# A change to a kernel

A Trainium2 kernel in raw Bass. Each change is traced through the code before it is run; then its result is given, and at the end why.

## The inputs

From the reference program:

~~~python
kernel_name = 'mk_decoder_preln_d1_seqx_r2_47a5e5'
~~~

The reference program's inputs, by name, type and shape:

~~~text
x: float32 [8, 224, 512]
ctx_512: float32 [8, 750, 256]
L0_attn_W_in: float32 [512, 2048]
L0_attn_conv_w: float32 [1024, 4]
L0_attn_conv_b: float32 [1024]
L0_attn_W_x: float32 [1024, 96]
L0_attn_W_dt: float32 [64, 1024]
L0_attn_b_dt: float32 [1024]
L0_attn_A_log: float32 [1024, 16]
L0_attn_D: float32 [1024]
L0_attn_W_out: float32 [1024, 512]
L0_xattn_Wq: float32 [512, 512]
L0_xattn_bq: float32 [512]
L0_xattn_Wk: float32 [256, 512]
L0_xattn_bk: float32 [512]
L0_xattn_Wv: float32 [256, 512]
L0_xattn_bv: float32 [512]
L0_xattn_Wo: float32 [512, 512]
L0_xattn_bo: float32 [512]
L0_ffn_rW1: float32 [512, 1024]
L0_ffn_rb1: float32 [1024]
L0_ffn_rW2: float32 [1024, 4]
L0_ffn_rb2: float32 [4]
L0_ffn_We1: float32 [4, 512, 2048]
L0_ffn_be1: float32 [4, 2048]
L0_ffn_We2: float32 [4, 2048, 512]
L0_ffn_be2: float32 [4, 512]
~~~

## The kernel

This version passes the check below. Parts that the changes do not touch are left out, as marked.

~~~python
from contextlib import ExitStack
import concourse.bass as bass
from concourse import mybir
F32 = mybir.dt.float32
F32R = mybir.dt.float32r
I32 = mybir.dt.int32
U32 = mybir.dt.uint32
ALU = mybir.AluOpType
ACT = mybir.ActivationFunctionType
AX = mybir.AxisListType
P = 128
EPS = 1e-5
B, L, DM = 8, 224, 512
T = B * L
TT = 112
NT = T // TT
KC = DM // P
# ... lines 18 to 44 left out
E, H = 4, 2048
# ... lines 46 to 49 left out
XS = (E * SLOTS // 512 + 1) * 512
def mamba_in(nc, x, W_in, conv_w, conv_b, W_x, W_dt, b_dt, ident_in, xb_d, z_d, dt_d, ut_d, bt_d, cs_d):
# ... lines 52 to 54 left out
    with ctx:
        def sb(name, shape, dt=F32):
            return ctx.enter_context(nc.sbuf_tensor("a_" + name, shape, dt))
        def sem(name):
            sems.append(nc.alloc_semaphore(name="a_" + name))
            return sems[-1]
        x_sb = sb("x", [TT, NT, DM])
        xn = sb("xn", [TT, 2, DM])
        xnTh, xnTl = sb("xnTh", [P, KC, T], F32R), sb("xnTl", [P, KC, T], F32R)
        st = sb("st", [TT, NT, 6])
        mv = sb("mv", [TT, NT, 2])
        rstd, shift = sb("rstd", [TT, NT]), sb("shift", [TT, NT])
# ... lines 67 to 87 left out
        bth, btl = (xn[:, i, 0:NT * NS] for i in range(2))
# ... lines 89 to 93 left out
        one_set, w_high, w_split, in_mm = sem("one_set"), sem("w_high"), sem("w_split"), sem("in_mm")
# ... lines 95 to 192 left out
        def _(pool):
# ... lines 194 to 198 left out
            def split_weights(n):
# ... lines 200 to 205 left out
                nc.gpsimd.tensor_tensor(winh[:, n % 2], raw, one[:].unsqueeze(2).to_broadcast([P, KC, P]), ALU.mult).then_inc(w_high, 1)
                pool.wait_ge(w_high, n + 1)
                nc.gpsimd.tensor_tensor(winl[:, n % 2], raw, winh[:, n % 2].bitcast(F32), ALU.subtract).then_inc(w_split, 1)
                if n + 2 < 2 * CC:
                    pool.wait_ge(w_split, n + 1)
                    load_weights(n + 2)
            def inputs(j):
                half, c, cols = item(j)
                pool.wait_ge(dt_done, j + 1)
                nc.gpsimd.tensor_tensor(xb[:, c, cols], xb[:, c, cols], steps[j % RING], ALU.mult).then_inc(u_done, 1)
# ... lines 216 to 226 left out
        def _(dve):
            nc.vector.memset(wdt[R:TT], 0.0).then_inc(wdt_zeroed, 1)
            nc.vector.memset(xpad[:, :, 0:TAPS - 1], 0.0).then_inc(pad_zeroed, 1)
            def statistics(g):
# ... lines 231 to 237 left out
                nc.vector.tensor_scalar(rstd[:, 4 * g:4 * g + 4], mv[:, 4 * g:4 * g + 4, 1], EPS, None, ALU.add).then_inc(var_done, 1)
            def deviations(g):
# ... lines 240 to 243 left out
                nc.vector.scalar_tensor_tensor(out=shift[:, 4 * g:4 * g + 4], in0=mv[:, 4 * g:4 * g + 4, 0], scalar=-1.0, in1=r,
                                               op0=ALU.mult, op1=ALU.mult).then_inc(shift_done, 1)
# ... lines 246 to 257 left out
            def convolution(n):
# ... lines 259 to 264 left out
                nc.vector.tensor_scalar(out, rows[:, :, 0:L], cw[:, c, 0:1], None, ALU.mult).then_inc(conv_step, 1)
                for k in range(1, TAPS):
                    dve.wait_ge(conv_step, (TAPS - 1) * n + k)
                    ins = nc.vector.scalar_tensor_tensor(out=out, in0=rows[:, :, k:k + L], scalar=cw[:, c, k:k + 1],
                                                         in1=out, op0=ALU.mult, op1=ALU.add)
                    ins.then_inc(conv_done if k == TAPS - 1 else conv_step, 1)
            dve.wait_ge(conv_loaded, 32)
            dve.wait_ge(xn_done, NT)
# ... lines 273 to 279 left out
            nc.vector.tensor_tensor(btl.bitcast(F32R), ps[0:TT, UT_BANK, 0:NT * NS], bth, ALU.subtract).then_inc(bt_split, 1)
            def softplus(j):
                dve.wait_ge(dt_mm, j + 1)
                dve.wait_ge(ln_done, j + 1)
                nc.vector.scalar_tensor_tensor(out=grouped(steps[j % RING]), in0=banks(DT_BANK), scalar=0.0, in1=grouped(steps[j % RING]),
                                               op0=ALU.max, op1=ALU.add).then_inc(dt_done, 1)
# ... lines 286 to 303 left out
        def _(act):
# ... lines 305 to 316 left out
            for i in range(NT):
# ... lines 318 to 325 left out
            high_rows(NT - 1)
# ... lines 327 to 372 left out
            nc.scalar.activation(bth.bitcast(F32R), ps[0:TT, UT_BANK, 0:NT * NS], ACT.Copy).then_inc(bt_high, 1)
# ... lines 374 to 392 left out
        def _(pe):
# ... lines 394 to 410 left out
            def gates(m):
                c, h = m // 2, m % 2
                pe.wait_ge(w_split, CC + c + 1)
# ... lines 414 to 423 left out
            def step_matmul(j, bank, done):
# ... lines 425 to 428 left out
                ins.then_inc(done, 1)
# ... lines 430 to 449 left out
            for g in range(G):
                pe.wait_ge(w_split, 1)
# ... lines 452 to 456 left out
            for c in range(1, CC):
                pe.wait_ge(w_split, c + 1)
# ... lines 459 to 476 left out
            for i in range(NT):
# ... lines 478 to 506 left out
def state_space(nc, A_log, D, ident_in, xb_d, z_d, dt_d, ut_d, bt_d, cs_d, y_d, ctxT_in, Wk, bk, Wv, kh_d, kl_d, v_d, xs_d):
# ... lines 508 to 510 left out
    with ctx:
        def sb(name, shape, dt=F32):
            return ctx.enter_context(nc.sbuf_tensor("s_" + name, shape, dt))
        def sem(name):
            return ctx.enter_context(nc.semaphore("s_" + name))
# ... lines 516 to 529 left out
        wk, wv, bkc = sb("wk", [P, CK, DM]), sb("wv", [P, CK, DM]), sb("bkc", [P, KC])
        cxT = sb("cxT", [P, 2, CK, CTX])
        kh, kl = sb("kh", [P, CTX], F32R), sb("kl", [P, CTX], F32R)
        v = sb("v", [CT, 2, DM])
# ... lines 534 to 541 left out
        y_stored, v_stored = ([sem(f"{n}{i}") for i in range(2)] for n in ("y_stored", "v_stored"))
# ... lines 543 to 558 left out
        def _(sp):
# ... lines 560 to 596 left out
            def store(u):
                sp.wait_ge(y_done, u + 1)
                sp.dma_start(cols(y_d, u), y[:, u % 2]).then_inc(y_stored[u % 2], 16)
# ... lines 600 to 610 left out
            def zero_rows(i):
                if i == 0:
                    sp.wait_ge(zero_set, 1)
                sp.dma_start(xs_d.rearrange("(a p r) d -> a p (r d)", p=P, r=2)[i], zero[:]).then_inc(zero_stored, 16)
# ... lines 615 to 652 left out
            for s in y_stored:
# ... lines 654 to 660 left out
        def _(pool):
            nc.gpsimd.memset(decay[:].rearrange("p a s n t -> p (a s n) t")[:, :, 0:2], 0.0).then_inc(edge_zeroed, 1)
            nc.gpsimd.memset(zero[:], 0.0).then_inc(zero_set, 1)
            for u in range(UNITS):
# ... lines 665 to 669 left out
                for k in range(NSEG):
                    pool.wait_ge(scan_done, NSEG * u + k + 1)
                    nc.gpsimd.tensor_tensor(hc[:, u % 2, k], h[:, u % 2, k, :, 2:SLOT], Cc[:, b % 2, k], ALU.mult).then_inc(hc_done, 1)
# ... lines 673 to 727 left out
        def _(dve):
# ... lines 729 to 732 left out
            for s in range(FA):
                at = diagonal(s)
                ins = nc.vector.tensor_scalar(diag[:, 0, at, :, s], bt[:, 0, at].bitcast(F32), mask[:, s:s + 1], None, ALU.mult)
            ins.then_inc(first_diag, 1)
            def low_keys(u):
# ... lines 738 to 743 left out
                nc.vector.scalar_tensor_tensor(out=kl[:].rearrange("p (a c) -> p a c", a=2), in0=kvps[:, :, 0:HALF],
                                               scalar=bkc[:, q:q + 1], in1=kh[:].bitcast(F32).rearrange("p (a c) -> p a c", a=2),
                                               op0=ALU.add, op1=ALU.subtract).then_inc(k_split, 1)
            def outputs(u):
# ... lines 748 to 750 left out
                nc.vector.scalar_tensor_tensor(out=acc, in0=late[:, u % 2, 0], scalar=Dv[:, u % CC:u % CC + 1],
                                               in1=acc, op0=ALU.mult, op1=ALU.add).then_inc(y1_done, 1)
                if u >= 2:
                    dve.wait_ge(y_stored[u % 2], 16 * (u // 2))
                dve.wait_ge(y1_done, u + 1)
                nc.vector.tensor_tensor(y[:, u % 2], acc, late[:, u % 2, 1], ALU.mult).then_inc(y_done, 1)
            for u in range(UNITS):
# ... lines 758 to 760 left out
                for k in range(NSEG):
# ... lines 762 to 767 left out
                    nc.vector.tensor_tensor_scan(h[:, u % 2, k].rearrange("p n t -> p (n t)"),
                                                 decay[:, u % 2, k].rearrange("p n t -> p (n t)"),
                                                 ub[:, s % 2, AT:AT + NS * SLOT], 0.0, ALU.mult, ALU.add).then_inc(scan_done, 1)
# ... lines 771 to 844 left out
def attention(nc, x, kh_d, kl_d, v_d, y_d, W_out, Wq, bq, bv, Wo, bo, rW1, rb1, rW2, rb2, ident_in,
# ... lines 846 to 854 left out
    with ctx:
        def sb(name, shape, dt=F32):
            return ctx.enter_context(nc.sbuf_tensor("t_" + name, shape, dt))
        def sem(name):
            return ctx.enter_context(nc.semaphore("t_" + name))
        ident = sb("ident", [P, P])
        wout, wq = sb("wout", [P, CC, DM]), sb("wq", [P, KC, DM])
        wo, rw1, rw2 = sb("wo", [P, KC, DM]), sb("rw1", [P, KC, RH]), sb("rw2", [P, RC, E])
        bqc, bvc, rb1c = sb("bqc", [P, KC]), sb("bvc", [P, KC]), sb("rb1c", [P, RC])
        bor, rb2r = sb("bor", [P, DM]), sb("rb2r", [P, E])
# ... lines 865 to 867 left out
        xt = sb("xt", [TT, 2, DM])
        xb = sb("xb", [TT, 2, 2, DM])
        k3 = sb("k3", [ROWS3 + 2, 2, 4, CTX], F32R)
        q3 = sb("q3", [ROWS3 + 2, 2, HEADS, L], F32R)
        v = sb("v", [CT, NC, DM])
        qh, ql = sb("qh", [P, 2, L], F32R), sb("ql", [P, 2, L], F32R)
        xn = [sb("xn1", [TT, 2, DM]), sb("xn2", [TT, 2, DM])]
# ... lines 875 to 882 left out
        lg = sb("lg", [TT, B, 2, E])
# ... lines 884 to 988 left out
        def _(pool):
            nc.gpsimd.memset(ones[:], 1.0).then_inc(ones_set, 1)
            def row_sum(g):
# ... lines 992 to 995 left out
                nc.gpsimd.tensor_tensor(part[:], p[:, 0:3], p[:, 3:6], ALU.add).then_inc(sum_step, 1)
                pool.wait_ge(sum_step, 2 * g + 1)
                nc.gpsimd.tensor_tensor(part[:, 0], part[:, 0], part[:, 1], ALU.add).then_inc(sum_step, 1)
# ... lines 999 to 1001 left out
                nc.gpsimd.tensor_tensor(rsum[:, g % PT], part[:, 0], part[:, 2], ALU.add).then_inc(sum_done, 1)
            def with_bias(b):
# ... lines 1004 to 1009 left out
                for u in range(2):
                    nc.gpsimd.tensor_tensor(xb[:, b % 2, u], xt[:, u], bor[0:TT], ALU.add).then_inc(x1b_done, 1)
# ... lines 1012 to 1017 left out
        def _(dve):
            def negative_max(s, u):
# ... lines 1020 to 1022 left out
                nc.vector.tensor_reduce(nmax[:, u, h:h + 1], ps[0:TT, 0:2, 0:EVEN], AX.XY, ALU.max, negate=True).then_inc(max_done, 1)
            def residual1(b, u):
                dve.wait_ge(x_loaded, 16 * (b + 1))
                dve.wait_ge(out_mm, 2 * b + u + 1)
                nc.vector.tensor_tensor(xt[:, u], ps[0:TT, (BANK5, BANK6)[u]], xt[:, u], ALU.add).then_inc(x1_done, 1)
            def residual2(b, u):
                dve.wait_ge(x1b_done, 2 * b + u + 1)
                dve.wait_ge(wo_mm, 2 * b + u + 1)
                nc.vector.tensor_tensor(xb[:, b % 2, u], ps[0:TT, (BANK6, BANK5)[u]], xb[:, b % 2, u], ALU.add).then_inc(x2_done, 1)
            def statistics(b, w):
# ... lines 1033 to 1040 left out
                nc.vector.tensor_scalar(rstd[:, w], mv[:, 2 * w:2 * w + 2, 1], EPS, None, ALU.add).then_inc(var[w], 1)
            def normalise(b, w):
# ... lines 1043 to 1050 left out
                for u in range(2):
                    nc.vector.tensor_scalar(xn[w][:, u], rows[:, u], mv[:, 2 * w + u, 0:1], rstd[:, w, u:u + 1],
                                            ALU.subtract, ALU.mult).then_inc(xn_done[w], 1)
            def low_queries(b, j):
# ... lines 1055 to 1058 left out
                nc.vector.scalar_tensor_tensor(out=ql[:, j % 2], in0=ps[:, BANK6, 0:L], scalar=bqc[:, j:j + 1],
                                               in1=qh[:, j % 2].bitcast(F32), op0=ALU.add, op1=ALU.subtract).then_inc(q_low, 1)
            def hidden(b, q, bank):
# ... lines 1062 to 1064 left out
                nc.vector.tensor_scalar(rh[:, q], ps[:, bank, 0:L], rb1c[:, q:q + 1], None, ALU.add).then_inc(rh_pre, 1)
            def logits(b):
                dve.wait_ge(lg_mm, 2 * b + 2)
                for u in range(2):
                    nc.vector.tensor_tensor(lg[:, b, u], ps[0:TT, BANK5, u * E:(u + 1) * E], rb2r[0:TT], ALU.add).then_inc(lg_done, 1)
            def outputs(J):
# ... lines 1071 to 1074 left out
                nc.vector.tensor_tensor(o[:], ps[:, PV_BANK, 0:L], rinv[:], ALU.mult).then_inc(o_read, 1)
# ... lines 1076 to 1078 left out
                nc.vector.tensor_scalar(oT[:, j], o[:], bvc[:, j:j + 1], None, ALU.add).then_inc(o_done, 1)
# ... lines 1080 to 1082 left out
            for r in range(4):
                nc.vector.tensor_scalar(k3[ROWS3:ROWS3 + 2, :, r], k3[ROWS3:ROWS3 + 2, :, r].bitcast(F32),
                                        onehot[ROWS3:ROWS3 + 2, r % 2:r % 2 + 1], None, ALU.add).then_inc(rows_set, 1)
# ... lines 1086 to 1175 left out
        def _(pe):
# ... lines 1177 to 1291 left out
            def logits(b):
                pe.wait_ge(rh_done, b + 1)
                pe.wait_ge(x1_done, 2 * batches(b + 4) - (b + 3 < B))
                for u in range(2):
                    for c in range(RC):
                        ins = nc.tensor.matmul(ps[0:TT, BANK5, u * E:(u + 1) * E], rh[:, c, u * TT:(u + 1) * TT], rw2[:, c],
                                               start=(c == 0), stop=(c == RC - 1))
                    ins.then_inc(lg_mm, 1)
            pe.wait_ge(first_loaded, 32)
            for it, sl, s in steps():
                a, c, last = it + 1, it - 1, it - 2
                if it == 0 and sl == 0:
                    pe.wait_ge(rest_loaded, 16 * N_REST)
                if among(s, STEPS):
                    scores(s, 0)
                if among(s - LAG, STEPS):
                    turned_scores(s - LAG)
                if among(a, B):
                    if sl < 4:
                        project(a, sl // 2, sl % 2)
                    if sl == 8:
                        for u in range(2):
                            turn_norm(a, 0, u)
                    if 9 <= sl < 9 + KC:
                        queries(a, sl - 9)
                if sl == 4 and among(last, B):
                    logits(last)
                if among(c, B):
                    if sl in (5, 6):
                        end_project(c, sl - 5)
                    if sl in (13, 14, 15):
                        hidden(c, {13: 4, 14: 6, 15: 7}[sl], BANK6)
                if among(s, STEPS):
                    scores(s, 1)
                if (s - PV_LAG) % 4 == 0 and among((s - PV_LAG) // 4, B * KC):
                    values((s - PV_LAG) // 4)
                if (s - SUM_LAG) % 4 == 0 and among((s - SUM_LAG) // 4, B * KC):
                    row_sums((s - SUM_LAG) // 4)
                if among(c, B):
                    if sl == 8:
                        for u in range(2):
                            turn_norm(c, 1, u)
                    if 9 <= sl < 14:
                        hidden(c, {9: 0, 10: 1, 11: 2, 12: 3, 13: 5}[sl], BANK5)
                if s % 2 == 0 and among((s - 2) // 2, STEPS // 2):
                    turn_max((s - 2) // 2)
def experts(nc, We1, be1, We2, be2, upper_in, ident_in, tile_starts_in, x2_d, xn_d, logits_d, xs_d, out):
    ctx = ExitStack()
    PAIRS = [(a, b) for a in range(E) for b in range(a + 1, E)]
    WG = 4
    CW = HC // WG
    GW = CW * P
    RING = 4
    AHEAD = 2
    HALVES = GT // P
    with ctx:
        def sb(name, shape, dt=F32):
            return ctx.enter_context(nc.sbuf_tensor("e_" + name, shape, dt))
        def sem(name):
            return ctx.enter_context(nc.semaphore("e_" + name))
        w1h, w1l = (sb(n, [P, WG, KC, GW], F32R) for n in ("w1h", "w1l"))
        w2h, w2l = (sb(n, [P, WG, CW, DM], F32R) for n in ("w2h", "w2l"))
        stage = sb("stage", [P, 4, 4, 512])
        b1, b2 = sb("b1", [P, E * HC]), sb("b2", [P, E, DM])
        ident, upper, ones = sb("ident", [P, P]), sb("upper", [TT, TT]), sb("ones", [TT, TT])
        one = sb("one", [P, 1])
        starts = sb("starts", [1, EG])
        lg, p, m, pm = (sb(n, [TT, NT, E]) for n in ("lg", "p", "m", "pm"))
        mx, total = sb("mx", [TT, NT]), sb("total", [TT, NT])
        ge = sb("ge", [TT, len(PAIRS), NT])
        r = sb("r", [TT, 2, NT])
        incl, slot, tmp, eq = (sb(n, [TT, NT, E]) for n in ("incl", "slot", "tmp", "eq"))
        choice = sb("choice", [TT, 2, NT])
        gate = sb("gate", [TT, 2, NT])
        index = sb("index", [TT, 2, NT], I32)
        taken = sb("taken", [1, E, EG])
        count = sb("count", [1, E])
        tiles = sb("tiles", [1, 2, E + 1])
        tiles_i = sb("tiles_i", [1, 2, E + 1], I32)
        xt = sb("xt", [P, HALVES, DM])
# ... lines 1372 to 1385 stand in the diff
        FIRST = {n: 1 + HC for n in ("h_mm", "h_done", "h_high", "h_split", "l2_mm")}
        def start(eng, names):
            for name in names.split():
                eng.sem_inc(S[name], FIRST.get(name, 1))
        def wait(eng, name, n):
            eng.wait_ge(S[name], n + FIRST.get(name, 1))
        block = ctx.enter_context(nc.Block())
        N_CONST = 3
        xs_v = xs_d.rearrange("(i h p) d -> i p h d", h=HALVES, p=P)
        out_v = out.rearrange("b (u p) d -> (b u) p d", p=TT)
        xn_v = xn_d.rearrange("(g b) p u d -> g p b u d", g=4)
        x2_v = x2_d.rearrange("(g b) p u d -> g p b u d", g=4)
        def weights(eng, n):
            e, g, second = n // (2 * WG), n % (2 * WG) // 2, n % 2
            src = We2[e].rearrange("(g c p) n -> g p c n", p=P, g=WG)[g] if second else \
                We1[e].rearrange("(k p) n -> p k n", p=P)[:, :, g * GW:(g + 1) * GW]
            eng.dma_start(stage[:, n % 4], src).then_inc(w_first[n % 4] if n < 8 else w_loaded[n % 4], 16)
        def wait_weights(eng, n):
            if n < 8:
                eng.wait_ge(w_first[n % 4], 16 * (n // 4 + 1))
            else:
                eng.wait_ge(w_loaded[n % 4], 16 * (n // 4 - 1))
        def wait_split(eng, n):
            if n < 4:
                eng.wait_ge(S["w_split_first"], n + 1)
            else:
                eng.wait_ge(S["w_split"], n + 1)
        def parts(n):
            g = n % (2 * WG) // 2
            return (w2h[:, g], w2l[:, g]) if n % 2 else (w1h[:, g], w1l[:, g])
        STEPS_TO_MASK = 5 + len(PAIRS) + E * (len(PAIRS) * 2 // E + 1)
        def counts(eng, e):
            return [eng.value_load(tiles_i[0:1, j, e:e + 1], min_val=0, max_val=E * EG) for j in range(2)]
        def expert_tiles(eng, e, first, body):
            taken_e, before = counts(eng, e)
            first(before + e)
            with eng.Fori(0, EG) as i:
                with eng.If(i < taken_e):
                    body(i, before + i, before + e + i)
        @block.sync
        def _(sp):
            start(sp, "lg_loaded consts x_loaded")
            sp.dma_start(lg[:].rearrange("p (b u) e -> p b u e", u=2), logits_d.rearrange("b p u e -> p b u e")).then_inc(S["lg_loaded"], 16)
            for dst, src in ((upper[:], upper_in), (starts[:], tile_starts_in)):
                sp.dma_start(dst, src).then_inc(S["lg_loaded"], 16)
            for dst, src in ((ident[:], ident_in), (b1[:], be1)):
                sp.dma_start(dst, src).then_inc(S["consts"], 16)
            for g in range(4):
                sp.dma_start(xn[g].rearrange("p (b u) d -> p b u d", u=2), xn_v[g]).then_inc(S["n_loaded"], 16)
            for n in range(4):
                weights(sp, n)
            for n in range(4, 8):
                sp.wait_ge(S["w_split_first"], n - 3)
                weights(sp, n)
            sp.dma_start(b2[:], be2.partition_broadcast(P)).then_inc(S["consts"], 16)
            wait(sp, "tiles_done", 1)
            sp.wait_ge(S["n_scattered"], 32 * NT)
            for e in range(E):
                def load(row, t):
# ... lines 1445 to 1455 stand in the diff
        def _(pool):
            start(pool, "ones_set waited")
            pool.sem_inc(S["w_split"], 4)
            nc.gpsimd.memset(ones[:], 1.0).then_inc(S["ones_set"], 1)
            nc.gpsimd.memset(one[:], 1.0).then_inc(S["ones_set"], 1)
            wait(pool, "ones_set", 2)
            def split(n):
                high, low = parts(n)
                wait_weights(pool, n)
                raw = stage[:, n % 4]
                if n >= 2 * WG:
                    nc.gpsimd.tensor_tensor(high, raw, one[:].unsqueeze(2).to_broadcast([P, 4, 512]), ALU.mult).then_inc(S["w_high"], 1)
                pool.wait_ge(S["w_high"], n + 1)
                nc.gpsimd.tensor_tensor(low, raw, high.bitcast(F32), ALU.subtract).then_inc(S["w_split"], 1)
                if n + 4 < 2 * WG * E:
                    pool.wait_ge(S["w_split"], n + 1)
                    weights(pool, n + 4)
            wait(pool, "slots_done", 2)
            pool.wait_ge(S["n_loaded"], 16 * 4)
            for i in range(NT):
                for k in range(2):
                    pool.indirect_dma_start(
                        out=xs_d, out_offset=bass.IndirectOffsetOnAxis(ap=index[:, k, i:i + 1], axis=0),
                        in_=xn[i // 4][:, i % 4], in_offset=None).then_inc(S["n_scattered"], 16)
            pool.wait_ge(S["n_scattered"], 32 * NT)
            for n in range(4, 2 * WG):
                split(n)
            wait(pool, "tiles_done", 1)
            for e in range(1, E):
                before = counts(pool, e)[1]
                for n in range(2 * WG * e, 2 * WG * (e + 1)):
                    g = n % (2 * WG) // 2
# ... lines 1488 to 1501 stand in the diff
            step = [0]
            def then(ins):
                step[0] += 1
                ins.then_inc(S["step"], 1)
                wait(dve, "step", step[0])
            def over_e(a):
                return a.unsqueeze(2).to_broadcast([TT, NT, E])
            v = nc.vector
            wait(dve, "lg_loaded", 48)
            then(v.tensor_reduce(mx[:], lg[:], AX.X, ALU.max))
            then(v.tensor_tensor(p[:], lg[:], over_e(mx[:]), ALU.subtract))
            wait(dve, "exped", 1)
            then(v.tensor_reduce(total[:], p[:], AX.X, ALU.add))
            then(v.reciprocal(total[:], total[:]))
            then(v.tensor_tensor(p[:], p[:], over_e(total[:]), ALU.mult))
            for n, (a, b) in enumerate(PAIRS):
                then(v.tensor_tensor(ge[:, n], p[:, :, a], p[:, :, b], ALU.is_ge))
            for e in range(E):
                lower = [n for n, (a, b) in enumerate(PAIRS) if b == e]
                higher = [n for n, (a, b) in enumerate(PAIRS) if a == e]
                terms = [(n, 1.0) for n in lower] + [(n, -1.0) for n in higher]
                then(v.tensor_scalar(r[:, 0], ge[:, terms[0][0]], terms[0][1], float(len(higher)), ALU.mult, ALU.add))
                for n, sign in terms[1:]:
                    then(v.scalar_tensor_tensor(out=r[:, 0], in0=ge[:, n], scalar=sign, in1=r[:, 0], op0=ALU.mult, op1=ALU.add))
                then(v.tensor_scalar(m[:, :, e], r[:, 0], 1.5, None, ALU.is_lt))
            then(v.tensor_tensor(pm[:], p[:], m[:], ALU.mult))
            wait(dve, "rank_mm", 1)
            for e in range(E):
                then(v.tensor_tensor_scan(incl[:, :, e], ones[:, 0:NT], ps[0:TT, 1, 0:NT * E].rearrange("p (i e) -> p i e", e=E)[:, :, e],
                                          0.0, ALU.mult, ALU.add))
            then(v.tensor_tensor(slot[:], incl[:], ps[0:TT, 1, 0:NT * E].rearrange("p (i e) -> p i e", e=E), ALU.subtract))
            then(v.tensor_tensor(slot[:], slot[:], ps[0:TT, 0, 0:NT * E].rearrange("p (i e) -> p i e", e=E), ALU.add))
            for e in range(E):
                then(v.tensor_scalar(slot[:, :, e], slot[:, :, e], float(e * SLOTS), None, ALU.add))
            FAR = float(E * SLOTS)
            then(v.tensor_scalar(tmp[:], slot[:], FAR, None, ALU.subtract))
            then(v.tensor_tensor(tmp[:], tmp[:], m[:], ALU.mult))
            then(v.tensor_reduce(choice[:, 0], tmp[:], AX.X, ALU.min))
            then(v.tensor_scalar(choice[:, 0], choice[:, 0], FAR, None, ALU.add))
            then(v.tensor_tensor(tmp[:], slot[:], m[:], ALU.mult))
            then(v.tensor_reduce(choice[:, 1], tmp[:], AX.X, ALU.max))
            for k in range(2):
                v.tensor_copy(index[:, k], choice[:, k]).then_inc(S["slots_done"], 1)
            for e in range(E):
                then(v.tensor_scalar(taken[:, e], starts[:], incl[0:1, NT - 1, e:e + 1], None, ALU.is_lt))
            then(v.tensor_reduce(count[:], taken[:], AX.X, ALU.add))
            then(v.memset(tiles[:], 0.0))
            then(v.tensor_copy(tiles[:, 0, 0:E], count[:]))
            for e in range(E):
                then(v.tensor_tensor(tiles[:, 1, e + 1:e + 2], tiles[:, 1, e:e + 1], count[:, e:e + 1], ALU.add))
            v.tensor_copy(tiles_i[:], tiles[:]).then_inc(S["tiles_done"], 1)
            for n in range(4):
                high, low = parts(n)
                wait_weights(dve, n)
                dve.wait_ge(S["w_high"], n + 1)
                v.tensor_tensor(low, stage[:, n % 4], high.bitcast(F32), ALU.subtract).then_inc(S["w_split_first"], 1)
# ... lines 1558 to 1564 stand in the diff
                def tokens(t):
                    for b in range(2):
                        wait(dve, "x_high", 2 * t + b + 1)
                        both = slice(2 * b, 2 * b + 2)
                        v.tensor_tensor(xTl[:, both].rearrange("p k t -> p (k t)"), ps[:, X_BANK + b],
                                        xTh[:, both].rearrange("p k t -> p (k t)").bitcast(F32), ALU.subtract).then_inc(S["x_split"], 1)
                def results(i, n, t):
                    for c in range(HC):
                        k = c % RING
                        wait(dve, "h_done", n * HC + c + 1)
                        v.tensor_tensor(hl[:, k], ps[:, H_BANK + k, 0:GT], hh[:, k].bitcast(F32), ALU.subtract).then_inc(S["h_split"], 1)
                    tokens(t + 1)
                    wait(dve, "l2_mm", n * HC + HC)
                    wait(dve, "y_stored", n * 16)
# ... lines 1579 to 1593 stand in the diff
            wait(act, "step", 2)
            nc.scalar.activation(p[:], p[:], ACT.Exp).then_inc(S["exped"], 1)
            for n in range(2 * WG):
                wait_weights(act, n)
                nc.scalar.activation(parts(n)[0], stage[:, n % 4], ACT.Copy).then_inc(S["w_high"], 1)
            wait(act, "consts", 16 * N_CONST)
            wait(act, "tiles_done", 1)
            for e in range(E):
                def tokens(t):
                    wait(act, "x_mm", t + 1)
                    for b in range(2):
                        nc.scalar.activation(xTh[:, 2 * b:2 * b + 2].rearrange("p k t -> p (k t)"), ps[:, X_BANK + b],
                                             ACT.Copy).then_inc(S["x_high"], 1)
                def hidden(i, n, t):
                    for c in range(HC):
                        wait(act, "h_mm", n * HC + c + 1)
                        wait(act, "l2_mm", n * HC + c - RING + 1)
                        hidden_in, bias = ps[:, H_BANK + c % RING, 0:GT], b1[:, e * HC + c:e * HC + c + 1]
                        nc.scalar.activation(hh[:, c % RING], hidden_in, ACT.Gelu, bias=bias).then_inc(S["h_high"], 1)
                        nc.scalar.activation(hidden_in, hidden_in, ACT.Gelu, bias=bias).then_inc(S["h_done"], 1)
                    tokens(t + 1)
                    wait(act, "y_done", 2 * n + 2)
# ... lines 1616 to 1622 stand in the diff
            start(pe, "rank_mm x_mm h_mm l2_mm")
            wait(pe, "lg_loaded", 48)
            wait(pe, "ones_set", 2)
            wait(pe, "step", STEPS_TO_MASK)
            for bank, w in ((0, upper), (1, ones)):
                ins = nc.tensor.matmul(ps[0:TT, bank, 0:NT * E], w[:], m[:].rearrange("p i e -> p (i e)"), start=True, stop=True)
            ins.then_inc(S["rank_mm"], 1)
            wait(pe, "consts", 16 * N_CONST)
            wait(pe, "tiles_done", 1)
            def products(out, stationary, moving, first, last):
                (sh, sl), (mh, ml) = stationary, moving
                nc.tensor.matmul(out, sh, mh, start=first, stop=False)
                nc.tensor.matmul(out, sh, ml, start=False, stop=False)
                return nc.tensor.matmul(out, sl, mh, start=False, stop=last)
            for e in range(E):
                def tokens(t):
                    pe.wait_ge(S["x_loaded"], 16 * t + 17)
                    wait(pe, "x_split", 2 * t)
                    for q in range(KC):
                        for s in range(HALVES):
                            at = (q % 2) * GT + s * P
                            ins = nc.tensor.transpose(ps[:, X_BANK + q // 2, at:at + P], xt[:, s, q * P:(q + 1) * P], ident[:])
                    ins.then_inc(S["x_mm"], 1)
                def tile(i, n, t):
                    wait(pe, "x_split", 2 * t + 2)
                    for step in range(HC + AHEAD):
                        if step < HC:
                            c = step
                            g, w = c // CW, slice(c % CW * P, c % CW * P + P)
                            if c % CW == 0:
                                wait_split(pe, 2 * WG * e + 2 * g)
                            wait(pe, "h_split", n * HC + c - RING + 1)
                            for q in range(KC):
                                ins = products(ps[:, H_BANK + c % RING, 0:GT], (w1h[:, g, q, w], w1l[:, g, q, w]),
                                               (xTh[:, q], xTl[:, q]), q == 0, q == KC - 1)
                            ins.then_inc(S["h_mm"], 1)
                        if step == HC - 1:
                            tokens(t + 1)
                        if step >= AHEAD:
                            c = step - AHEAD
                            g, k = c // CW, c % RING
                            if c % CW == 0:
                                wait_split(pe, 2 * WG * e + 2 * g + 1)
                            if c == 0:
                                wait(pe, "y_done", 2 * n)
                            wait(pe, "h_split", n * HC + c + 1)
                            for s in range(HALVES):
                                rows = slice(s * P, s * P + P)
                                ins = products(ps[:, Y_BANK + s], (hh[:, k, rows], hl[:, k, rows]),
                                               (w2h[:, g, c % CW], w2l[:, g, c % CW]), c == 0, c == HC - 1)
                            ins.then_inc(S["l2_mm"], 1)
                expert_tiles(pe, e, tokens, tile)
def decoder(nc, a, out):
    def scratch(name, shape):
        return nc.dram_tensor(name, shape, F32, kind="Internal").ap()
    xb_d, z_d, dt_d, y_d = (scratch(n, (CC, P, T)) for n in ("xb_d", "z_d", "dt_d", "y_d"))
    ut_d, bt_d = scratch("ut_d", (2, T + PAD, DI)), scratch("bt_d", (2, T + PAD, NS))
    cs_d = scratch("cs_d", (B, NSEG, NS, SEG))
    kh_d, kl_d, v_d = scratch("kh_d", (B, KC, P, CTX)), scratch("kl_d", (B, KC, P, CTX)), scratch("v_d", (B, NC, CT, DM))
    q_d = scratch("q_d", (2, B, KC, P, L))
    x2_d, xn_d, logits_d = (scratch(n, (B, TT, 2, w)) for n, w in (("x2_d", DM), ("xn_d", DM), ("logits_d", E)))
    xs_d = scratch("xs_d", (XS, DM))
    s, t, f = "L0_attn_", "L0_xattn_", "L0_ffn_"
    mamba_in(nc, a["x"], a[s + "W_in"], a[s + "conv_w"], a[s + "conv_b"], a[s + "W_x"], a[s + "W_dt"], a[s + "b_dt"],
             a["identity"], xb_d, z_d, dt_d, ut_d, bt_d, cs_d)
    state_space(nc, a[s + "A_log"], a[s + "D"], a["identity"], xb_d, z_d, dt_d, ut_d, bt_d, cs_d, y_d,
                a["ctxT"], a[t + "Wk"], a[t + "bk"], a[t + "Wv"], kh_d, kl_d, v_d, xs_d)
    attention(nc, a["x"], kh_d, kl_d, v_d, y_d, a[s + "W_out"], a[t + "Wq"], a[t + "bq"], a[t + "bv"], a[t + "Wo"], a[t + "bo"], a[f + "rW1"], a[f + "rb1"], a[f + "rW2"], a[f + "rb2"],
              a["identity"], q_d, x2_d, xn_d, logits_d)
    experts(nc, a[f + "We1"], a[f + "be1"], a[f + "We2"], a[f + "be2"], a["upper"], a["identity"], a["tile_starts"],
            x2_d, xn_d, logits_d, xs_d, out)
_INS = ["x", "ctx_512"] + ["L0_attn_" + n for n in ("W_in", "conv_w", "conv_b", "W_x", "W_dt", "b_dt", "A_log", "D", "W_out")] \
    + ["L0_xattn_" + n for n in ("Wq", "bq", "Wk", "bk", "Wv", "bv", "Wo", "bo")] \
    + ["L0_ffn_" + n for n in ("rW1", "rb1", "rW2", "rb2", "We1", "be1", "We2", "be2")]
_COLUMNS = ["L0_attn_conv_b", "L0_attn_b_dt", "L0_attn_D", "L0_xattn_bq", "L0_xattn_bk", "L0_xattn_bv", "L0_ffn_rb1", "L0_ffn_be1"]
def kernel(**inputs):
    import numpy as np
    import concourse.bacc as bacc
    from concourse.bass_utils import run_bass_kernel_spmd
    arrays = {name: np.asarray(inputs[name]) for name in _INS}
# ... lines 1703 to 1711 left out
    out = nc.dram_tensor("out", (B, L, DM), F32, kind="ExternalOutput").ap()
# ... lines 1713 to 1715 left out
~~~

## The check

Each version is built for the chip and then run in the instruction-level simulator with its race detector on. The run must end, and the outputs must be finite and agree with the reference within bounds. A version can fail by a data race, a semaphore race, a deadlock, NaN or inf, wrong values, a read of memory that it has not written, or a refusal by the build. The simulator fills memory that was never written with NaN and refuses most reads of bytes that still belong to an earlier tile. The race detector takes semaphore waits and drains, with what follows from them, as order. Queue order serves between TensorE's matmuls and transposes, except in the row-tile case below; on another engine it does not order a compute instruction's write after an earlier compute instruction's read, whatever the distance. It also counts as data races, when nothing orders them, two engines on one PSUM bank and 32-partition quadrant, reads included; two matmuls from different row tiles of one tiling mode into one bank and quadrant; and two Pool instructions in which different Q7 cores both read or both write the same 16 partitions, the cores being counted from each operand's start partition. A wait on an engine's compute instruction covers its earlier compute instructions. Most reads of SBUF or PSUM bytes last written under another tensor's name are refused, padding included.

## Change 1, to the kernel above

~~~diff
--- before.py
+++ after.py
@@ -1372,14 +1372,15 @@
         xTh, xTl = sb("xTh", [P, KC, GT], F32R), sb("xTl", [P, KC, GT], F32R)
         hh, hl = sb("hh", [P, RING, GT], F32R), sb("hl", [P, RING, GT], F32R)
         y = sb("y", [P, HALVES, DM])
+        early = sb("early", [TT, 4, DM])
         ps = ctx.enter_context(nc.psum_tensor("e_ps", [P, 8, 512], F32))
         H_BANK, Y_BANK, X_BANK = 0, 4, 6
         xn = [part[0:TT, g].bitcast(F32) for part, g in ((w1l, 2), (w1l, 3), (w2l, 2), (w2l, 3))]
-        back = [w1h[0:TT].bitcast(F32), w1l[0:TT].bitcast(F32)]
+        back = w1l[0:TT].bitcast(F32)
         S = {n: sem(n) for n in (
             "consts lg_loaded step ones_set exped n_loaded rank_mm slots_done tiles_done n_scattered "
             "w_high w_split_first w_split waited x_loaded x_mm x_high x_split h_mm h_done h_high h_split l2_mm y_done y_stored "
-            "x2_loaded combined out_stored").split()}
+            "gated early_gathered early_scaled early_combined x2_loaded combined out_stored").split()}
         w_first = [sem(f"w_first{i}") for i in range(4)]
         w_loaded = [sem(f"w_loaded{i}") for i in range(4)]
         r_gathered = [sem(f"r_gathered{i}") for i in range(4)]
@@ -1445,11 +1446,8 @@
                     wait(sp, "x_mm", t)
                     sp.dma_start(xt[:], xs_v[bass.ds(row, 1)].rearrange("a p h d -> (a p) h d")).then_inc(S["x_loaded"], 16)
                 expert_tiles(sp, e, lambda t: load(e * EG, t), lambda i, n, t: load(i + (e * EG + 1), t + 1))
-            sp.wait_ge(S["w_split"], 2 * WG * E)
-            for g in range(4):
-                sp.dma_start(stage[0:TT, g].rearrange("p (b u) d -> p b u d", u=2), x2_v[g]).then_inc(S["x2_loaded"], 16)
             for i in range(0, NT, 2):
-                wait(sp, "combined", 2 * i + 2)
+                wait(sp, "combined", i + 1)
                 sp.dma_start(out_v[i], stage[0:TT, i // 4, i % 4]).then_inc(S["out_stored"], 16)
             sp.wait_ge(S["out_stored"], 16 * NT)
         @block.gpsimd
@@ -1488,14 +1486,35 @@
                     wait(pool, "l2_mm" if n % 2 else "h_mm", before * HC + (g + 1) * CW - HC)
                     pool.sem_inc(S["waited"])
                     split(n)
+            pool.wait_ge(S["w_split"], 2 * WG * E)
+            for g in range(4):
+                pool.dma_start(stage[0:TT, g].rearrange("p (b u) d -> p b u d", u=2), x2_v[g]).then_inc(S["x2_loaded"], 16)
+            wait(pool, "y_stored", before * 16)
+            pool.sem_inc(S["waited"])
+            def gather(k, i, out, done):
+                pool.indirect_dma_start(
+                    out=out, out_offset=None, in_=xs_d,
+                    in_offset=bass.IndirectOffsetOnAxis(ap=index[:, k, i:i + 1], axis=0)).then_inc(done, 16)
+            pool.wait_ge(S["gated"], 2)
+            pool.wait_ge(S["x2_loaded"], 16 * 4)
+            for i in range(NT + 2):
+                if i < NT:
+                    if i >= 4:
+                        pool.wait_ge(S["early_combined"], i - 3)
+                    gather(0, i, early[:, i % 4], S["early_gathered"])
+                if i >= 2:
+                    n = i - 2
+                    pool.wait_ge(S["early_gathered"], 16 * (n + 1) if n < NT - 2 else 16 * NT)
+                    x2 = stage[0:TT, n // 4, n % 4]
+                    row = early[:, n % 4]
+                    nc.gpsimd.tensor_scalar(row, row, gate[:, 0, n:n + 1], None, ALU.mult).then_inc(S["early_scaled"], 1)
+                    pool.wait_ge(S["early_scaled"], n + 1)
+                    nc.gpsimd.tensor_tensor(x2, x2, row, ALU.add).then_inc(S["early_combined"], 1)
             last = counts(pool, E)[1]
             wait(pool, "y_stored", last * 16)
             pool.sem_inc(S["waited"])
             for i in range(NT):
-                for k in range(2):
-                    pool.indirect_dma_start(
-                        out=back[k][:, i // 4, i % 4], out_offset=None, in_=xs_d,
-                        in_offset=bass.IndirectOffsetOnAxis(ap=index[:, k, i:i + 1], axis=0)).then_inc(r_gathered[i // 4], 16)
+                gather(1, i, back[:, i // 4, i % 4], r_gathered[i // 4])
         @block.vector
         def _(dve):
             start(dve, "step slots_done tiles_done x_split h_split y_done combined")
@@ -1558,7 +1577,8 @@
             for k in range(2):
                 then(v.tensor_tensor(eq[:], slot[:], over_e(choice[:, k]), ALU.is_equal))
                 then(v.tensor_tensor(eq[:], eq[:], pm[:], ALU.mult))
-                then(v.tensor_reduce(gate[:, k], eq[:], AX.X, ALU.add))
+                v.tensor_reduce(gate[:, k], eq[:], AX.X, ALU.add).then_inc(S["gated"], 1)
+                dve.wait_ge(S["gated"], k + 1)
             wait(dve, "consts", 16 * N_CONST)
             wait(dve, "tiles_done", 1)
             for e in range(E):
@@ -1579,15 +1599,12 @@
                     for s in range(HALVES):
                         v.tensor_tensor(y[:, s], ps[:, Y_BANK + s], b2[:, e], ALU.add).then_inc(S["y_done"], 1)
                 expert_tiles(dve, e, tokens, results)
-            dve.wait_ge(S["x2_loaded"], 16 * 4)
+            dve.wait_ge(S["early_combined"], NT)
             for i in range(NT):
                 x2 = stage[0:TT, i // 4, i % 4]
-                dve.wait_ge(r_gathered[i // 4], 16 * 2 * 4)
-                for k in range(2):
-                    v.scalar_tensor_tensor(out=x2, in0=back[k][:, i // 4, i % 4], scalar=gate[:, k, i:i + 1],
-                                           in1=x2, op0=ALU.mult, op1=ALU.add).then_inc(S["combined"], 1)
-                    if k == 0:
-                        wait(dve, "combined", 2 * i + 1)
+                dve.wait_ge(r_gathered[i // 4], 16 * 4)
+                v.scalar_tensor_tensor(out=x2, in0=back[:, i // 4, i % 4], scalar=gate[:, 1, i:i + 1],
+                                       in1=x2, op0=ALU.mult, op1=ALU.add).then_inc(S["combined"], 1)
         @block.scalar
         def _(act):
             start(act, "exped x_high h_high h_done y_stored")
@@ -1616,7 +1633,7 @@
                     act.dma_start(xs_v[bass.ds(i + e * EG, 1)].rearrange("a p h d -> (a p) h d"), y[:]).then_inc(S["y_stored"], 16)
                 expert_tiles(act, e, tokens, hidden)
             for i in range(1, NT, 2):
-                wait(act, "combined", 2 * i + 2)
+                wait(act, "combined", i + 1)
                 act.dma_start(out_v[i], stage[0:TT, i // 4, i % 4]).then_inc(S["out_stored"], 16)
         @block.tensor
         def _(pe):
~~~

### Trace

1. Hunks, in order.
 - Tensors: adds `early` [TT,4,DM]; `back` shrinks to the `w1l` view; new semaphores `gated`, `early_gathered`, `early_scaled`, `early_combined`.
 - sync: the four `x2_v` loads into `stage` leave; its `combined` wait becomes `i + 1`.
 - gpsimd: takes the x2 loads, a wait on `y_stored` at `before * 16`, a 16-row early loop for choice 0 (gather, scale, add), then late gathers for choice 1 only.
 - vector: the gate reduces increment `gated` instead of `step`; the final loop does one combine per row, after `early_combined`.
 - scalar: the `combined` wait becomes `i + 1`.

2. Space. T = 8·224 = 1792, TT = 112, NT = 16. HC = 16, so CW = 4 and GW = 512; two q blocks of GT fill a 512-wide bank, so GT = 256. In bytes per partition:
 - `w1h`, `w1l`, `w2h`, `w2l`: 4·32768 = 131072; `stage` 32768, giving 163840.
 - `b1` 256, `b2` 8192, `ident` 512, `upper` and `ones` 448 each, `one` 4, giving 173700.
 - `lg`, `p`, `m`, `pm` and `incl`, `slot`, `tmp`, `eq`: 2048. `mx`, `total` 128; `ge` 384; `r`, `choice`, `gate`, `index` 512; `starts`, `taken`, `count`, `tiles`, `tiles_i` about 240. Running total about 177012.
 - `xt` 4096, `xTh` and `xTl` 8192, `hh` and `hl` 8192, `y` 4096, giving about 201588.
 - `early` 4·512·4 = 8192, giving about 209780.
 The Trainium skill's SBUF page leaves about 208 KiB after the descriptor scratch. About 3000 bytes remain; padding of some thirty small tensors to 32 bytes stays below that. It fits.

3. x2 loads into `stage`. Are the last weights still being read? `pool.wait_ge(S["w_split"], 2 * WG * E)` asks for 32. The counter starts at 4 through `pool.sem_inc(S["w_split"], 4)`, and splits 4 to 31 add 28. For n >= 8 both readers are Pool instructions, and the low part waits for `w_high`. For n < 8 the vector and scalar readers precede the slot's reloading through `w_split_first`, `w_high` and `w_split`. All reads of `stage` are over. The four loads share `x2_loaded`, but the only wait is the full `16 * 4`, before any early add. Closed.

4. Does choice 0 need expert 3? `choice[:, 0]` is the minimum slot over a token's two chosen experts and `choice[:, 1]` the maximum. Slots rise by `e * SLOTS`, so the minimum belongs to expert 0, 1 or 2. After the loop `for e in range(1, E)`, `before` holds the number of tiles before expert 3. `wait(pool, "y_stored", before * 16)` therefore asks for every store of the first three experts, with the starting 1 added by `FIRST`. Can a later store help meet this wait? `results` waits for `y_stored` at `n * 16` before rewriting `y`, so store n begins only after the previous one has landed. The count is unambiguous.

5. Meanwhile the scalar engine stores expert 3's tiles at row `i + e * EG` of `xs_v`. Does that overlap the early gathers? The gathered rows lie in the earlier experts' slots, the stored rows in expert 3's. The scatters with `out=xs_d` are already issued 32 at a time without a wait between them, onto disjoint rows, so disjoint indirect accesses to `xs_d` are accepted in the code that passes. No fault here.

6. `gated`. It counts 1 and 2 on Vector; `dve.wait_ge(S["gated"], k + 1)` holds the next write of `eq`, and Pool waits for 2 before reading `gate`. The waits on `step` are for 2 and `STEPS_TO_MASK`, both earlier than the removed steps, and the Python counter follows the remaining ones. `gate[:, 0, n:n + 1]` is an fp32 [112,1] scalar in SBUF and every new Pool operand is in SBUF.

7. The early loop by hand.
 - i = 0: gather 0 into slot 0. i = 1: gather 1 into slot 1, with no wait between them.
 - i = 2: gather 2 into slot 2, then n = 0 and `early_gathered` >= 16.
 - i = 8: `early_combined` >= 5, gather 8 into slot 0; then n = 6 and `early_gathered` >= 112, with gathers 7 and 8 already issued.
 - i = 16: no gather; n = 14 waits for 256. i = 17: n = 15 waits for 256.
 Slot reuse: gather 8 overwrites slot 0, whose last user is row 4, the fifth add. `early_combined` >= 5 covers it. Scale before add is covered by `early_scaled`.

8. Question: does `early_gathered` >= 16 at i = 2 mean that gather 0 has landed? Gathers 0, 1 and 2 have all been issued, each with `.then_inc(done, 16)` on the one semaphore. Nothing has waited for gather 0 before gather 1 or 2 starts. The Trainium skill's DMA page states that the increments come from the sixteen engines separately, that they finish independently, and that a wait for `16·(k+1)` on a semaphore shared by DMAs in flight can pass on a later DMA's early completions. Ten from gather 0 and six from gather 1 give 16 with part of `early[:, 0]` still unwritten. Being on the Pool queue does not help: the page gives no completion order for DMAs of one issuing engine.

9. Does some other wait close it? `early_combined` first applies at i = 4 and speaks of rows already consumed on the same weak wait. At n = 6, a wait of 112 can likewise be met with increments of gathers 7 and 8. Only n = 14 and n = 15 wait for the whole 256. The other shared counts in the printed code avoid this: `n_scattered` is waited at `32 * NT`, `n_loaded` at `16 * 4`, and weight slots use `w_first[n % 4]` and `w_loaded[n % 4]`. Here four slots share one counter. Different increments can meet the wait, so the suspicion stands.

10. The tail. Late gathers go to `w1l` after `wait(pool, "y_stored", last * 16)`, when every tile's products are complete; each quarter is waited at `16 * 4` on its own `r_gathered`, full for four gathers. Vector waits for `early_combined` >= 16 before touching `stage`. `combined` rises once per row, and both storing engines wait for `i + 1` plus the starting 1. Can the waits form a cycle? Expert 3's weights are all split before Pool enters the early loop, so the other engines finish expert 3's tiles without it. Closed.

11. The space, the choice of experts, the slot reuse and the final counts hold. The fault found is the partial wait on `early_gathered`, present from n = 0 on every schedule as an ambiguous wait. The unordered read of `early` is its consequence, and a semaphore race is its most direct name. The doubt left is whether the detector takes the increments of one Pool DMA queue as ordered. The forecast is a semaphore race.

Verdict before the run: it fails with a semaphore race (chance of passing: 23 in 100).

### Result

The version failed with a semaphore race.

~~~text
SemaphoreRace: Pool (I-19544) waits for semaphore $231 e_early_gathered >= 16, which can be met by Pool (I-19536) (incremented it to 16) and also by Pool (I-19542) (incremented it to 48): on hardware the wait may pass after either.
~~~

## Trying a fix

Steps 8 and 9 found it: I-19544 is the wait of row 0 for `e_early_gathered >= 16`, I-19536 the gather bringing 16, I-19542 the third gather, bringing 48. Each slot needs its own counter; `r_gathered[i % 4]` is free then, with late waits raised by 64.

~~~diff
--- before.py
+++ after.py
@@ -1381,5 +1381,5 @@
             "consts lg_loaded step ones_set exped n_loaded rank_mm slots_done tiles_done n_scattered "
             "w_high w_split_first w_split waited x_loaded x_mm x_high x_split h_mm h_done h_high h_split l2_mm y_done y_stored "
-            "gated early_gathered early_scaled early_combined x2_loaded combined out_stored").split()}
+            "gated early_scaled early_combined x2_loaded combined out_stored").split()}
         w_first = [sem(f"w_first{i}") for i in range(4)]
         w_loaded = [sem(f"w_loaded{i}") for i in range(4)]
@@ -1502,8 +1502,8 @@
                     if i >= 4:
                         pool.wait_ge(S["early_combined"], i - 3)
-                    gather(0, i, early[:, i % 4], S["early_gathered"])
+                    gather(0, i, early[:, i % 4], r_gathered[i % 4])
                 if i >= 2:
                     n = i - 2
-                    pool.wait_ge(S["early_gathered"], 16 * (n + 1) if n < NT - 2 else 16 * NT)
+                    pool.wait_ge(r_gathered[n % 4], 16 * (n // 4 + 1))
                     x2 = stage[0:TT, n // 4, n % 4]
                     row = early[:, n % 4]
@@ -1603,5 +1603,5 @@
             for i in range(NT):
                 x2 = stage[0:TT, i // 4, i % 4]
-                dve.wait_ge(r_gathered[i // 4], 16 * 4)
+                dve.wait_ge(r_gathered[i // 4], 16 * 2 * 4)
                 v.scalar_tensor_tensor(out=x2, in0=back[:, i // 4, i % 4], scalar=gate[:, 1, i:i + 1],
                                        in1=x2, op0=ALU.mult, op1=ALU.add).then_inc(S["combined"], 1)
~~~

Gather n + 4 is issued only after `early_combined` has reached n + 1, hence after row n's wait on the same counter, so no later increment can meet that wait. Each counter ends the early loop at 64, fully waited for, and four late gathers bring it to 128. No semaphore or byte is added. The remaining risk is a hidden data race between the early gathers and expert 3's stores to `xs_d`, should the detector take an indirect read as the whole tensor. Chance of passing: 80 in 100.

The patched version passed the check.

The run confirms, for the simulator only, as the patched version was not run on a chip, that one counter per slot cures the fault. It adds no order beyond row n's own gather: three gathers can still be in flight, and no part of the change is given up. The raised late wait, `16 * 2 * 4`, follows from reusing `r_gathered`; no run tested it alone. The printed code shows no other place to mend.

## Why change 1 failed

The deciding rule comes from the message and from the Trainium skill's DMA page: DMAs in flight on one semaphore can together reach a count before the first has landed, so where a wait asks for only some of them, each slot in flight should have its own semaphore. An increment that the wait does not count is safe when it is ordered after the wait, or after the increments that the wait counts; a DMA's increment, in flight beside those counted, races when it is ordered after neither.

Before the change, choice-0 rows were gathered with choice 1, and Vector waited for all eight gathers of a quarter, `16 * 2 * 4`, before reading any.

A run of the failing version on a chip could go wrong: Pool could scale a partly landed row of `early`. The page reports stale reads of this kind on trn2; for this kernel, not run.

The trace in hindsight. Steps 8 and 9 decided it, on the schedule traced in step 7. Recounted: 28 splits plus 4 give 32; at i = 8 the row is n = 6, waiting for 112 with gathers 7 and 8 issued; rows 14 and 15 wait for 256; the space total is about 209780 bytes of about 208 KiB. That total rests partly on left-out lines (`EG`, `GT`, `HC`), the first as a guess. The message settles step 11's doubt: the detector does not take these increments of one Pool queue as ordered. The patched version's pass settles, for the checker, the space and step 5's overlap of early gathers with expert 3's stores; the patch changes only the semaphores and counts of the gathers, not the tensors or the rows accessed.

To carry over. When a change pipelines DMAs through several buffer slots, find for each wait the increments of its semaphore that it does not count. If one of them is ordered neither after the wait nor after the increments that it counts, the wait is ambiguous. One cure is a semaphore per slot, with the slot's next DMA issued only after the wait for its previous one; another is to wait for all that can be in flight. Apart from this, a slot may be overwritten only after the last read of its data.
